# A change to a kernel

A Trainium2 kernel in raw Bass. Each change is traced through the code before it is run; then its result is given, and at the end why.

## The inputs

The reference program's inputs, by name, type and shape:

~~~text
x: float32 [128, 128, 64]
adj: float32 [128, 128, 128]
nodemask: float32 [128, 128]
L0_gnn_W1: float32 [128, 192]
L0_gnn_b1: float32 [192]
L0_gnn_W2: float32 [192, 64]
L0_gnn_b2: float32 [64]
L1_gnn_W0: float32 [64, 128]
L1_gnn_b0: float32 [128]
L1_gnn_W1: float32 [128, 128]
L1_gnn_b1: float32 [128]
L1_gnn_W2: float32 [128, 128]
L1_gnn_b2: float32 [128]
L1_gnn_Wout: float32 [128, 64]
L1_gnn_bout: float32 [64]
L2_gnn_weight: float32 [64, 64]
L2_gnn_bias: float32 [64]
L2_gnn_gamma: float32 [64]
L2_gnn_beta: float32 [64]
L3_gnn_t: float32 []
L3_gnn_W1: float32 [128, 64]
L3_gnn_b1: float32 [64]
L3_gnn_W2: float32 [64, 64]
L3_gnn_b2: float32 [64]
L3_gnn_E1: float32 [128, 64]
L3_gnn_be1: float32 [64]
L3_gnn_E2: float32 [64, 1]
L3_gnn_be2: float32 [1]
~~~

## The kernel

This version passes the check below. Parts that the changes do not touch are left out, as marked.

~~~python
import concourse.bass as bass
from concourse import mybir
from contextlib import ExitStack
F32 = mybir.dt.float32
F16 = mybir.dt.float16
I32 = mybir.dt.int32
ALU = mybir.AluOpType
ACT = mybir.ActivationFunctionType
AX = mybir.AxisListType
def gnn_stack_kernel(nc, a, out):
    B, N, F = a["x"].shape
    H = a["L0_gnn_W2"].shape[0]
# ... lines 13 to 28 left out
    XC = 512
    NXC = B * F // XC
    GX = XC // F
    ctx = ExitStack()
    with ctx:
        def sb(name, shape, dt=F32):
            return ctx.enter_context(nc.sbuf_tensor(name, shape, dt))
# ... lines 36 to 73 left out
        beta = sb("beta", [N, F])
# ... lines 75 to 85 left out
        var = sb("var", [N, B])
        dif = sb("dif", [N, B])
        msum = sb("msum", [N, B])
        std = sb("std", [N, B])
# ... lines 90 to 139 left out
        SLOT = (1, 2, 4, 5)
# ... lines 141 to 145 left out
        stat = acc[:, 2, GS * F:GS * F + 6 * F].rearrange("p (k f) -> p k f", f=F)
# ... lines 147 to 183 left out
        loads = [
# ... lines 185 to 190 left out
            (gamma[:, :], spread(a["L2_gnn_gamma"], F)), (beta[:, :], spread(a["L2_gnn_beta"], F)),
# ... lines 192 to 204 left out
        every = slice(0, B)
        halves = (slice(0, B // 2), slice(B // 2, B))
        most, last_ones = slice(0, 3 * B // 4), slice(3 * B // 4, B)
        def layernorm_std(act, n, cols=every):
            act.wait_ge(s_var64, n)
            nc.scalar.activation(std[:, cols], var[:, cols], ACT.Sqrt, bias=eps_col[:, 0:1], scale=1.0 / F)\
              .then_inc(s_std, 1)
        def layernorm_var(dve, n, cols=every):
            v = nc.vector
            m0, q0, m1, q1 = (bn6[:, cols, k] for k in (1, 2, 4, 5))
            v.tensor_tensor(msum[:, cols], m0, m1, ALU.add)
            v.tensor_tensor(dif[:, cols], m0, m1, ALU.subtract)
            v.tensor_tensor(var[:, cols], q0, q1, ALU.add).then_inc(s_lnstep, 1)
            dve.wait_ge(s_lnstep, 2 * n - 1)
            v.scalar_tensor_tensor(out=dif[:, cols], in0=dif[:, cols], scalar=F / 4.0, in1=dif[:, cols],
                                   op0=ALU.mult, op1=ALU.mult).then_inc(s_lnstep, 1)
            dve.wait_ge(s_lnstep, 2 * n)
            v.tensor_tensor(var[:, cols], var[:, cols], dif[:, cols], ALU.add).then_inc(s_var64, 1)
        def layernorm_rstd(dve, n, cols=every):
            v = nc.vector
            dve.wait_ge(s_std, n)
            v.reciprocal(rstd[:, cols], std[:, cols]).then_inc(s_rstd, 1)
            dve.wait_ge(s_rstd, n)
            v.scalar_tensor_tensor(out=nmr[:, cols], in0=msum[:, cols], scalar=-0.5, in1=rstd[:, cols],
                                   op0=ALU.mult, op1=ALU.mult).then_inc(s_ln, 1)
# ... lines 230 to 280 left out
        def unit(pair, first, count):
            return slots[:, pair * SU * SW:(pair + 1) * SU * SW].rearrange("p (t c) -> p t c", c=SW)[:, first:first + count, 0:H]
# ... lines 283 to 318 left out
        def pe_host_ranks(pe, g, p):
# ... lines 320 to 324 left out
            for q in range(GS):
                cols = slice(q * N, (q + 1) * N)
                nc.tensor.matmul(pA3[:, cols], rankT[:, cols], host[:, p, cols], start=False, stop=(q == GS - 1))
            for q in range(GS):
                cols = slice(q * N, (q + 1) * N)
                last = nc.tensor.matmul(pH[:, cols], host[:, p, cols], ident16[:, :], start=True, stop=True)
# ... lines 331 to 449 left out
        def act_rank(act, g, p, first, count):
            act.wait_ge(s_rank, g + 1)
            for t in range(first, first + count):
                last = nc.scalar.activation(rs[:, p, :, t, :], pA3[:, :].rearrange("p (q j) -> p q j", q=GS),
                                            ACT.Copy, bias=-float(t))
            if first + count == SC:
                last.then_inc(s_rs, 1)
        def act_rank_nodes(act, g):
            act.wait_ge(s_rkT, g + 1)
            act.wait_ge(s_first, g + 1)
            for q in range(GS):
                cols = slice(q * N, (q + 1) * N)
                last = nc.scalar.activation(rankT[:, cols], pA3[:, cols], ACT.Identity, bias=shift[:, q:q + 1])
# ... lines 463 to 510 left out
        def dve_rows(dve, g):
            v = nc.vector
            dve.wait_ge(s_dc, g + 1)
            v.scalar_tensor_tensor(out=over[:, :, :], in0=pSmall[:, 0:GS].unsqueeze(2).broadcast_to([N, GS, NC]),
                                   scalar=1.0 / SS, in1=cand[:, :].unsqueeze(1).broadcast_to([N, GS, NC]),
                                   op0=ALU.mult, op1=ALU.subtract).then_inc(s_nop, 1)
            v.tensor_scalar(degp[:, :], pSmall[:, 0:GS], float(SS - 1), None, ALU.add).then_inc(s_degp, 1)
            dve.wait_ge(s_nop, 9 * g + 1)
            v.tensor_scalar(rounded[:, :, :], over[:, :, :], 1.0 / SS, WHOLE, ALU.max, ALU.add).then_inc(s_nop, 1)
# ... lines 520 to 526 left out
        def dve_count_full(dve, g):
            v = nc.vector
            dve.wait_ge(s_nop, 9 * g + 3)
            v.tensor_reduce(nfull[:, :], over[:, :, :], AX.X, ALU.add).then_inc(s_nop, 1)
        def dve_own(dve, g):
            v = nc.vector
            dve.wait_ge(s_nop, 9 * g + 4)
            v.tensor_scalar(chunks[:, ds(g * GS, GS)], nfull[0:1, :], 1.0, None, ALU.add)
            v.tensor_scalar(own[:, :], nfull[:, :], float(SC), float(SC * MINC), ALU.mult, ALU.add).then_inc(s_nop, 1)
# ... lines 536 to 540 left out
        def dve_pieces(dve, g):
            v = nc.vector
            dve.wait_ge(s_nop, 9 * g + 6)
            v.tensor_scalar(least[:, :], left[:, :], float(SS - 1), -1.0, ALU.max, ALU.add).then_inc(s_nop, 1)
            dve.wait_ge(s_nop, 9 * g + 7)
            v.tensor_scalar(whole[:, :], least[:, :], 1.0 / SS, WHOLE, ALU.mult, ALU.add).then_inc(s_nop, 1)
            dve.wait_ge(s_nop, 9 * g + 8)
            v.tensor_scalar(pieces[:, :], whole[:, :], WHOLE, None, ALU.subtract).then_inc(s_pieces, 1)
        def dve_pads(dve, g, p):
            v = nc.vector
            dve.wait_ge(s_pieces, g + 1)
            v.scalar_tensor_tensor(out=pad[:, :], in0=pieces[:, :], scalar=-float(SS), in1=left[:, :],
                                   op0=ALU.mult, op1=ALU.add).then_inc(s_nop, 1)
        def dve_neg_pads(dve, g, p):
            v = nc.vector
            dve.wait_ge(s_nop, 9 * g + 9)
            v.tensor_scalar(neg_pad[:, p, :], pad[:, :], -float(SS - 1), 1.0 / SU, ALU.add, ALU.mult).then_inc(s_n, 1)
        def dve_first_rows(dve, g, p):
# ... lines 559 to 561 left out
            nc.vector.tensor_tensor(end[:, :], pSmall[:, 0:GS], pieces[:, :], ALU.add)
            nc.vector.scalar_tensor_tensor(out=shift[:, :], in0=pSmall[:, 0:GS], scalar=float(SS), in1=own[:, :],
                                           op0=ALU.mult, op1=ALU.subtract).then_inc(s_first, 1)
# ... lines 565 to 571 left out
        def dve_host_rows(dve, g, p):
            dve.wait_ge(s_from, g + 1)
            nc.vector.tensor_tensor(host[:, p, :], host[:, p, :], inside, ALU.mult).then_inc(s_host, 1)
# ... lines 575 to 587 left out
        def dve_half(k, q):
            sums = acc[:, q, :].rearrange("p (t h) -> p t h", t=SU)
            nc.vector.scalar_tensor_tensor(out=sums, in0=unit((q + k) % 2, 0, SU), scalar=0.0, in1=sums,
                                           op0=ALU.min, op1=ALU.add).then_inc(s_free[k], 1)
# ... lines 592 to 629 left out
        def dve_update(dve, b):
# ... lines 631 to 633 left out
            nc.vector.tensor_tensor(xb, pU, xb, ALU.add).then_inc(s_x0, 1)
# ... lines 635 to 641 left out
        def pool_sum(pool, b, g, q, total, first):
# ... lines 643 to 646 left out
            if not (known(b) and b == B - 1):
                pool.reg_add(first, total, 1)
                pool.wait_ge(s_D, first)
            else:
                pool.reg_add(first, total, B)
                pool.wait_ge(s_free[1], first)
            nc.gpsimd.tensor_tensor(acc[:, q, 0:2 * H], acc[:, q, 0:2 * H], acc[:, q, 2 * H:4 * H], ALU.add)
            shared = acc2[:, q % 2, :]
            nc.gpsimd.tensor_tensor(shared[:, 0:H], shared[:, 0:H], shared[:, H:2 * H], ALU.add).then_inc(s_half, 1)
            pool.wait_ge(s_half, b + 1)
            nc.gpsimd.tensor_tensor(hm2[:, q % 2, 0:H], shared[:, 0:H], shared[:, 2 * H:3 * H], ALU.add).then_inc(s_hm, 1)
        with nc.Block() as block:
# ... lines 659 to 730 left out
            def _(act):
# ... lines 732 to 734 left out
                nc.scalar.activation(std[:, 0:1], eps_col[:, 0:1], ACT.Sqrt)
# ... lines 736 to 786 left out
            def _(dve):
# ... lines 788 to 815 left out
                v.tensor_scalar(row_slots[0:1, :], row_i[0:1, :], -float(SS), None, ALU.mult)
                settled(v.tensor_scalar(cand[:, :], cand_i[:, :], float(SC) / SS, -1.0 / SS, ALU.mult, ALU.add))
# ... lines 818 to 827 left out
                settled(v.tensor_tensor(wac[0:F, 0:H], w1a[:, :], w1b[:, :], ALU.add))
                v.tensor_copy(wac[0:F, H:2 * H], w1b[:, :])
                settled(v.tensor_scalar(wac[:, 0:H], wac[:, 0:H], -1.0, None, ALU.mult))
# ... lines 831 to 839 left out
                settled(v.tensor_reduce(cnt_col[:, :], bank[1][:, 0:B], AX.X, ALU.add))
# ... lines 841 to 845 left out
                v.tensor_scalar(unscale[:, :], wexp[:, :], -(2.0 ** -8), None, ALU.mult)
                settled(v.reciprocal(wscale[:, :], wexp[:, :]))
                settled(v.tensor_scalar(wscale[:, :], wscale[:, :], 2.0 ** 8, None, ALU.mult))
                settled(v.tensor_scalar(wac[:, :], wac[:, :], wscale[0:F + 1, :], None, ALU.mult))
# ... lines 850 to 908 left out
            def _(pool):
# ... lines 910 to 937 left out
                first = pool.alloc_register("pool_next_difference")
# ... lines 939 to 941 left out
                def step(b, g, u, q, nxt, p, use):
                    if not (known(b) and b + 2 >= B):
                        pool_low(pool, b + 2, (q + 2) % GS)
                    pool_sum(pool, b, g, q, total, first)
# ... lines 946 to 970 left out
        with nc.Block() as block:
            @block.tensor
            def _(pe):
# ... lines 974 to 978 left out
                with pe.Fori(0, NI) as i:
                    for st in range(ST):
                        for u in range(2):
# ... lines 982 to 989 left out
                            for q in range(GS if st != 1 else 0):
                                cols = slice(q * N, (q + 1) * N)
                                if st == 0:
                                    last = nc.tensor.matmul(ps[0:F + 1, cols], h1[:, u, q, :],
                                                            adjT[:, ds((b0 + q) * N, N)], start=True, stop=True)
                                elif st in (3, 5):
                                    last = nc.tensor.matmul(ps[:, cols], msg[:, u, cols],
                                                            adjT[:, ds((b0 + q) * N, N)], start=True, stop=True)
                                elif st in (2, 4):
                                    w = l1w1 if st == 2 else l1w2
                                    last = nc.tensor.matmul(ps[:, cols], hid[:, u, cols], w[:, :], start=True, stop=True)
                                else:
                                    last = nc.tensor.matmul(ps[:, q * F:(q + 1) * F], hid[:, u, cols], l1wo[:, :],
# ... lines 1003 to 1030 left out
            def _(pool):
# ... lines 1032 to 1034 left out
                with pool.Fori(0, NI) as i:
                    for u in range(2):
                        pool.wait_ge(s_p1[u], ST * i + ST - 1)
                        adj_g = adjT[:, ds(grp(u, i) * GS * N, GS * N)].rearrange("p (q j) -> p q j", q=GS)
                        g.tensor_tensor(adj_g, adj_g, ident[:, :].unsqueeze(1).broadcast_to([N, GS, N]), ALU.add)
            @block.vector
            def _(dve):
# ... lines 1042 to 1047 left out
                def pair_stats(i, first, count):
                    for e in range(first, first + count):
                        last = stats(2 * GS * i + e)
                    return last
                def group_pair(i, before):
                    for st in (2, 4):
                        for u in range(2):
                            dve.wait_ge(s_p1[u], ST * i + st + 1)
                            bias = l1b1 if st == 2 else l1b2
                            nc.vector.tensor_tensor(
                                msg[:, u, :].rearrange("p (q d) -> p q d", q=GS),
                                l1_bank(u, st)[:, :].rearrange("p (q d) -> p q d", q=GS),
                                bias[:, :].unsqueeze(1).broadcast_to([N, GS, D1]), ALU.add).then_inc(s_c1[u], 1)
# ... lines 1061 to 1068 left out
                    for u in range(2):
                        dve.wait_ge(s_p1[u], ST * i + ST)
                        nc.vector.tensor_tensor(up3[u], l1_bank(u, ST - 1)[:, 0:GS * F].rearrange("p (q f) -> p q f", q=GS),
                                                l1bo[:, :].unsqueeze(1).broadcast_to([N, GS, F]), ALU.add)\
                          .then_inc(s_c1[u], 1)
                    for u in range(2):
                        dve.wait_ge(s_c1[u], ST * i + ST)
                        nc.vector.tensor_tensor(up3[u], up3[u],
                                                nm[:, ds(GS * grp(u, i), GS)].unsqueeze(2).broadcast_to([N, GS, F]),
                                                ALU.mult).then_inc(s_t1[u], 1)
                    for u in range(2):
                        xg = x[:, ds(GS * grp(u, i) * F, GS * F)]
                        dve.wait_ge(s_t1[u], 2 * i + 1)
                        nc.vector.tensor_tensor(xg, xg, upd[:, u, :], ALU.add).then_inc(s_t1[u], 1)
# ... lines 1083 to 1111 left out
        with nc.Block() as block:
            @block.tensor
            def _(pe):
                def neighbours(i, u):
                    pe.wait_ge(s_hn2[u], i + 1)
                    for q in range(GS):
                        odd = q % 2
                        first = (SLOT[q] - 1 + odd) * F
                        last = nc.tensor.matmul(bank[4 * u][:, (q // 2) * N:(q // 2 + 1) * N],
                                                hn[:, u, first:first + 2 * F],
# ... lines 1122 to 1144 left out
                    for q in range(GS):
                        norm_graph(s_hn2[u], u, GS * u, q, q == GS - 1)
                layernorm_std(act, 6, last_ones)
                act.wait_ge(s_ln, 6)
                with act.Fori(0, NI - 1) as i:
                    for u in range(2):
                        act.wait_ge(s_agg2[u], i + 1)
                        for q in range(GS):
                            norm_graph(s_hn2[u], u, GS * grp(u, i + 1), q, q == GS - 1)
            @block.vector
            def _(dve):
                v = nc.vector
                dve.wait_ge(s_bn1, NI)
                layernorm_var(dve, 6, last_ones)
                layernorm_rstd(dve, 6, last_ones)
                def copy_sums(i, u):
                    dve.wait_ge(s_agg2[u], i + 1)
                    v.tensor_copy(msg[:, u, 0:2 * N], bank[4 * u][:, 0:2 * N]).then_inc(s_aggs2[u], 1)
                def write_y(i, u):
                    b0 = GS * grp(u, i)
                    dve.wait_ge(s_lin2[u], i + 1)
                    v.tensor_tensor(y[:, ds(b0 * F, GS * F)].rearrange("p (q f) -> p q f", q=GS),
                                    bank[4 * u + 1][:, 0:GS * F].rearrange("p (q f) -> p q f", q=GS),
                                    l2b[:, :].unsqueeze(1).broadcast_to([N, GS, F]), ALU.add).then_inc(s_y2[u], 1)
                def stats_y(i, u):
                    b0 = GS * grp(u, i)
                    dve.wait_ge(s_y2[u], i + 1)
                    for q in range(GS):
                        last = v.bn_stats(bn6[:, ds(b0 + q, 1), :].rearrange("p a t -> p (a t)"),
                                          y[:, ds((b0 + q) * F, F)])
                    return last
                def pair(i):
                    for u in range(2):
                        ahead = following(i, u)
                        if ahead is not None:
                            copy_sums(*ahead)
                        before = preceding(i, u)
                        if before is not None:
                            stats_y(*before)
                        write_y(i, u)
                copy_sums(0, 0)
                pairs(dve, pair)
                stats_y(NI - 1, 1).then_inc(s_sq, 1)
                m0, q0, m1, q1 = (bn6[:, :, k] for k in (1, 2, 4, 5))
                dve.wait_ge(s_sq, 1)
                v.tensor_tensor(dif[:, :], m0, m0, ALU.mult)
                v.tensor_tensor(msum[:, :], m1, m1, ALU.mult)
                v.tensor_tensor(var[:, :], q0, q1, ALU.add).then_inc(s_sq, 1)
                dve.wait_ge(s_sq, 2)
                v.tensor_tensor(dif[:, :], dif[:, :], msum[:, :], ALU.add).then_inc(s_sq, 1)
                dve.wait_ge(s_sq, 3)
                v.scalar_tensor_tensor(out=ss[:, :], in0=dif[:, :], scalar=F / 2.0, in1=var[:, :],
                                       op0=ALU.mult, op1=ALU.add).then_inc(s_sq, 1)
        s_nrm = sem("row_norms_ready")
        s_y = [sem(f"y_chunk_normalised{k}") for k in range(2)]
        s_cutmask = sem("block_mask_step")
        s_ms = sem("y_masked_sums_made")
        s_blk = sem("own_blocks_cut")
        s_tot = sem("blocks_added_up")
        s_vb = sem("batchnorm_step")
        s_mean = sem("batchnorm_mean_ready")
        s_d = [sem(f"y_chunk_centred{k}") for k in range(2)]
        s_dq = sem("y_chunk_squared")
        s_dms = sem("y_square_chunk_summed")
        s_var = sem("batchnorm_std_ready")
        s_ya = sem("y_chunk_scaled")
        s_yb = sem("y_chunk_shifted")
        s_yc = sem("y_chunk_masked_relu")
        s_xn = sem("x_updated_layer2")
        s_bn2 = sem("layer3_stats_made")
        s_hn3 = [sem(f"l3_h_normalised{u}") for u in range(2)]
        s_agg3 = [sem(f"l3_neighbours_summed{u}") for u in range(2)]
        s_aggs3 = [sem(f"l3_neighbour_sums_copied{u}") for u in range(2)]
        s_lin3 = [sem(f"l3_hidden_made{u}") for u in range(2)]
        s_tanh = [sem(f"l3_tanh_made{u}") for u in range(2)]
        s_dh = [sem(f"l3_product_made{u}") for u in range(2)]
        s_xb = [sem(f"l3_x_with_bias_made{u}") for u in range(2)]
        s_new = [sem(f"l3_x_updated{u}") for u in range(2)]
        s_out = [sem(f"stored{u}") for u in range(2)]
        s_lnq = sem("l3_scales_step")
# ... lines 1225 to 1234 stand in the diff
        def xc(c):
            return x[:, ds(c * XC, XC)]
        def g3(ap):
            return ap.rearrange("p (g f) -> p g f", f=F)
        def per_graph(t, c):
# ... lines 1240 to 1250 stand in the diff
            v.tensor_tensor(xc(c), xc(c), yc(c), ALU.add).then_inc(s_xn, 1)
            dve.wait_ge(s_xn, c + 1)
# ... lines 1253 to 1265 stand in the diff
            dve.wait_ge(s_lnq, 6 * k + 1)
            v.tensor_scalar(var[:, cols], var[:, cols], 1.0 / F, EPS, ALU.mult, ALU.add)
            v.scalar_tensor_tensor(out=dif[:, cols], in0=dif[:, cols], scalar=0.25, in1=dif[:, cols],
                                   op0=ALU.mult, op1=ALU.mult).then_inc(s_lnq, 1)
            dve.wait_ge(s_lnq, 6 * k + 2)
# ... lines 1271 to 1277 stand in the diff
            dve.wait_ge(s_lnq, 6 * k + 4)
            v.tensor_tensor(error, error, var[:, cols], ALU.mult).then_inc(s_lnq, 1)
            dve.wait_ge(s_lnq, 6 * k + 5)
            v.scalar_tensor_tensor(out=rstd[:, cols], in0=error, scalar=1.5, in1=root, op0=ALU.add, op1=ALU.mult)             .then_inc(s_lnq, 1)
# ... lines 1282 to 1295 stand in the diff
                dve.wait_ge(s_agg3[u], i + 1)
                v.tensor_copy(msg[:, u, :], bank[4 * u][:, :]).then_inc(s_aggs3[u], 1)
            def update(i, u):
                if i > 0:
                    dve.wait_ge(s_out[u], 16 * i)
                v.tensor_tensor(upd[:, u, :].rearrange("p (q f) -> p q f", q=GS),
                                x[:, ds(GS * grp(u, i) * F, GS * F)].rearrange("p (q f) -> p q f", q=GS),
                                l3b2[:, :].unsqueeze(1).broadcast_to([N, GS, F]), ALU.add).then_inc(s_xb[u], 1)
                dve.wait_ge(s_dh[u], i + 1)
                dve.wait_ge(s_xb[u], i + 1)
# ... lines 1306 to 1318 stand in the diff
                if i > 0:
# ... lines 1320 to 1332 stand in the diff
                act.wait_ge(s_yb, c + 1)
                for b in range(c * GX + half * GX // 2, c * GX + (half + 1) * GX // 2):
                    yb = y[:, b * F:(b + 1) * F]
                    last = act.activation(yb, yb, ACT.Relu, scale=nm[:, b:b + 1])
                last.then_inc(s_yc, 1)
            def norm_group(i, u):
                if u == 0 and i % QC == 0:
                    act.wait_ge(s_ln3, i // QC + 1)
                for q in range(GS):
                    norm_graph(s_hn3[u], u, GS * grp(u, i), q, q == GS - 1)
            nc.scalar.activation(cnt_col[:, 0:1], eps_col[:, 0:1], ACT.Tanh)
            for c in range(LEAD - 1):
                masked_relu(c, 0)
                masked_relu(c, 1)
            norm_group(0, 0)
            norm_group(0, 1)
            masked_relu(LEAD - 1, 0)
            masked_relu(LEAD - 1, 1)
            for i in range(NI):
                for u in range(2):
                    if i + 1 < NI:
                        act.wait_ge(s_agg3[u], i + 1)
                        norm_group(i + 1, u)
                    act.wait_ge(s_lin3[u], i + 1)
                    nc.scalar.activation(hid[:, u, 0:2 * N], bank[4 * u + 1][:, 0:2 * N], ACT.Tanh,
                                         bias=l3b1[:, 0:1]).then_inc(s_tanh[u], 1)
                    if i + LEAD < NXC:
                        masked_relu(i + LEAD, u)
        def normalise(eng, ops, k):
            with eng.Fori(0, NXC // 2) as n:
                c = 2 * n + k
                ops.tensor_tensor(g3(yc(c)), g3(yc(c)), per_graph(ss, c), ALU.mult).then_inc(s_y[k], 1)
        def centre(eng, ops, k):
            with eng.Fori(0, NXC // 2) as n:
                c = 2 * n + k
                ops.tensor_tensor(g3(yc(c)), g3(yc(c)), per_feature(stat[:, 1, :]), ALU.subtract).then_inc(s_d[k], 1)
        with nc.Block() as block:
            @block.tensor
            def _(pe):
                for c in range(NXC):
                    pe.wait_ge(s_y[c % 2], c // 2 + 1)
                    last = nc.tensor.matmul(bank[0][0:GX, :], nm[:, c * GX:(c + 1) * GX], y[:, c * XC:(c + 1) * XC],
                                            start=(c == 0), stop=(c == NXC - 1))
                last.then_inc(s_ms, 1)
                pe.wait_ge(s_blk, 1)
                nc.tensor.matmul(bank[1][:, :], ones[0:GX, :], blk, start=True, stop=True).then_inc(s_tot, 1)
                for c in range(NXC):
                    pe.wait_ge(s_dq, c + 1)
                    nc.tensor.matmul(bank[2][0:GX, :], nm[:, c * GX:(c + 1) * GX], tmp[:, 2 + c % 2, :],
                                     start=(c == 0), stop=(c == NXC - 1)).then_inc(s_dms, 1)
                pe.wait_ge(s_blk, 2)
                nc.tensor.matmul(bank[3][:, :], ones[0:GX, :], blk, start=True, stop=True).then_inc(s_tot, 1)
                def neighbours(i, u):
                    pe.wait_ge(s_hn3[u], i + 1)
                    ps = bank[4 * u]
                    for q in range(GS):
                        odd = q % 2
                        first = (SLOT[q] - 1 + odd) * F
                        nc.tensor.matmul(ps[:, (q // 2) * N:(q // 2 + 1) * N], hn[:, u, first:first + 2 * F],
                                         adjT[:, ds((GS * grp(u, i) + q) * N, N)], start=(odd == 0), stop=(odd == 1))
                    for t in range(GS // 2):
                        first = SLOT[2 * t] * F
                        last = nc.tensor.transpose(ps[:, (2 + t) * N:(3 + t) * N], hn[:, u, first:first + 2 * F],
                                                   ident[:, :])
                    last.then_inc(s_agg3[u], 1)
                def hidden(i, u):
                    pe.wait_ge(s_aggs3[u], i + 1)
                    nc.tensor.matmul(bank[4 * u + 1][:, 0:2 * N], l3wb[:, :], msg[:, u, 0:2 * N], start=True, stop=False)
                    nc.tensor.matmul(bank[4 * u + 1][:, 0:2 * N], l3wa[:, :], msg[:, u, 2 * N:4 * N],
                                     start=False, stop=True).then_inc(s_lin3[u], 1)
                def product(i, u):
                    pe.wait_ge(s_tanh[u], i + 1)
                    if not (known(i) and i == 0):
                        pe.wait_ge(s_new[u], i)
                    for t in range(GS // 2):
                        last = nc.tensor.matmul(bank[4 * u + 2][:, t * 2 * F:(t + 1) * 2 * F],
                                                hid[:, u, t * N:(t + 1) * N], l3w2[:, :], start=True, stop=True)
                    last.then_inc(s_dh[u], 1)
                def pair(i):
                    for u in range(2):
                        ahead, behind = following(i, u), preceding(i, u)
                        if ahead is not None:
                            neighbours(*ahead)
                        hidden(i, u)
                        if behind is not None:
                            product(*behind)
                neighbours(0, 0)
                pairs(pe, pair)
                product(NI - 1, 1)
            @block.vector
            def _(dve):
                v = nc.vector
                steps = [0]
                def settled(ins):
                    steps[0] += 1
                    ins.then_inc(s_vb, 1)
                    dve.wait_ge(s_vb, steps[0])
                dve.wait_ge(s_nrm, 1)
                settled(v.tensor_scalar(ss[:, :], ss[:, :], 1e-12, None, ALU.max))
                settled(v.reciprocal(ss[:, :], ss[:, :]))
                normalise(dve, v, 0)
                dve.wait_ge(s_ms, 1)
                dve.wait_ge(s_cutmask, 3)
                v.tensor_tensor(blk, bank[0][0:GX, :], block_mask, ALU.mult).then_inc(s_blk, 1)
                dve.wait_ge(s_tot, 1)
                settled(v.tensor_reduce(stat[:, 0, :], bank[1][:, :].rearrange("p (g f) -> p f g", f=F), AX.X, ALU.add))
                v.tensor_scalar(stat[:, 1, :], stat[:, 0, :], rcnt[:, :], None, ALU.mult).then_inc(s_mean, 1)
                dve.wait_ge(s_mean, 1)
                centre(dve, v, 0)
                dve.wait_ge(s_dms, NXC)
                v.tensor_tensor(blk, bank[2][0:GX, :], block_mask, ALU.mult).then_inc(s_blk, 1)
                dve.wait_ge(s_tot, 2)
                settled(v.tensor_reduce(stat[:, 2, :], bank[3][:, :].rearrange("p (g f) -> p f g", f=F), AX.X, ALU.add))
                settled(v.tensor_scalar(stat[:, 3, :], stat[:, 2, :], rcnt[:, :], None, ALU.mult))
                dve.wait_ge(s_var, 1)
                settled(v.reciprocal(stat[:, 5, :], stat[:, 4, :]))
                settled(v.tensor_tensor(stat[:, 5, :], stat[:, 5, :], gamma[:, :], ALU.mult))
                fold_in(dve)
            @block.scalar
            def _(act):
                act.activation(ss[:, :], ss[:, :], ACT.Sqrt).then_inc(s_nrm, 1)
                for c in range(NXC):
                    act.wait_ge(s_d[c % 2], c // 2 + 1)
                    if c >= 2:
                        act.wait_ge(s_dms, c - 1)
                    act.activation(tmp[:, 2 + c % 2, :], yc(c), ACT.Square).then_inc(s_dq, 1)
                act.wait_ge(s_vb, 5)
                act.activation(stat[:, 4, :], stat[:, 3, :], ACT.Sqrt, bias=eps_col[:, 0:1]).then_inc(s_var, 1)
                fold_in_act(act)
            @block.gpsimd
            def _(pool):
                g = nc.gpsimd
                g.memset(block_mask, 1.0).then_inc(s_cutmask, 1)
                pool.wait_ge(s_cutmask, 1)
                g.affine_select(out=block_mask, in_=block_mask, compare_op=ALU.is_ge, fill=0.0,
                                base=0, pattern=[[1, XC]], channel_multiplier=-F).then_inc(s_cutmask, 1)
                pool.wait_ge(s_cutmask, 2)
                g.affine_select(out=block_mask, in_=block_mask, compare_op=ALU.is_ge, fill=0.0,
                                base=F - 1, pattern=[[-1, XC]], channel_multiplier=F).then_inc(s_cutmask, 1)
                pool.wait_ge(s_vb, 2)
# ... lines 1473 to 1479 stand in the diff
                    for u in range(2):
                        sp.wait_ge(s_new[u], i + 1)
                        sp.dma_start(out_v[:, ds(GS * grp(u, i), GS), :],
                                     upd[:, u, :].rearrange("p (q f) -> p q f", q=GS)).then_inc(s_out[u], 16)
                for u in range(2):
                    sp.wait_ge(s_out[u], 16 * NI)
_INS = ["x", "adj", "nodemask", "L0_gnn_W1", "L0_gnn_b1", "L0_gnn_W2", "L0_gnn_b2",
        "L1_gnn_W0", "L1_gnn_b0", "L1_gnn_W1", "L1_gnn_b1", "L1_gnn_W2", "L1_gnn_b2",
        "L1_gnn_Wout", "L1_gnn_bout", "L2_gnn_weight", "L2_gnn_bias", "L2_gnn_gamma",
        "L2_gnn_beta", "L3_gnn_W1", "L3_gnn_b1", "L3_gnn_W2", "L3_gnn_b2"]
_OUTS = [((128, 128, 64), "float32")]
def kernel(**inputs):
    import numpy as _np
    import concourse.bacc as _bacc
    from concourse import mybir as _mybir
    from concourse.bass_utils import run_bass_kernel_spmd as _run
    nc = _bacc.Bacc("TRN2", target_bir_lowering=False, num_devices=1)
    arrays, args = {}, {}
    for name in _INS:
        v = _np.ascontiguousarray(inputs[name])
        arrays[f"in_{name}_dram"] = v
        args[name] = nc.dram_tensor(f"in_{name}_dram", v.shape, _mybir.dt.from_np(v.dtype), kind="ExternalInput").ap()
    outs = [nc.dram_tensor(f"out_{i}_dram", s, _mybir.dt.from_np(_np.dtype(d)), kind="ExternalOutput").ap()
            for i, (s, d) in enumerate(_OUTS)]
    gnn_stack_kernel(nc, args, outs[0])
    r = _run(nc, [arrays], core_ids=[0])
    return r.results[0]["out_0_dram"]
~~~

## The check

Each version is built for the chip and then run in the instruction-level simulator with its race detector on. The run must end, and the outputs must be finite and agree with the reference within bounds. A version can fail by a data race, a semaphore race, a deadlock, NaN or inf, wrong values, a read of memory that it has not written, or a refusal by the build. The simulator fills memory that was never written with NaN and refuses most reads of bytes that still belong to an earlier tile.

## Change 1, to the kernel above

~~~diff
--- before.py
+++ after.py
@@ -1225,10 +1225,10 @@
         s_ln3 = sem("l3_scales_ready")
         s_minus = sem("minus_half_set")
         s_root = sem("inverse_root_estimated")
-        minus_half = sb("minus_half", [N, 4 * GX])
         LEAD = 6
-        QC = 4
-        QG = QC * GX
+        QC = 3
+        NB = (NXC + QC - 1) // QC
+        minus_half = sb("minus_half", [N, QC * GX])
         blk, block_mask = tmp[0:GX, 0, :], tmp[0:GX, 1, :]
         def yc(c):
             return y[:, ds(c * XC, XC)]
@@ -1240,11 +1240,11 @@
             return t[:, ds(c * GX, GX)].unsqueeze(2).broadcast_to([N, GX, F])
         def per_feature(t):
             return t.unsqueeze(1).broadcast_to([N, GX, F])
-        def scale_and_shift(dve, c):
-            v = nc.vector
-            v.tensor_tensor(g3(yc(c)), g3(yc(c)), per_feature(stat[:, 5, :]), ALU.mult).then_inc(s_ya, 1)
-            dve.wait_ge(s_ya, c + 1)
-            v.tensor_tensor(g3(yc(c)), g3(yc(c)), per_feature(beta[:, :]), ALU.add).then_inc(s_yb, 1)
+        def scale_chunk(c):
+            nc.vector.tensor_tensor(g3(yc(c)), g3(yc(c)), per_feature(stat[:, 5, :]), ALU.mult).then_inc(s_ya, 1)
+        def shift_chunk(pool, c):
+            pool.wait_ge(s_ya, c + 1)
+            nc.gpsimd.tensor_tensor(g3(yc(c)), g3(yc(c)), per_feature(beta[:, :]), ALU.add).then_inc(s_yb, 1)
         def add_to_x(dve, c):
             v = nc.vector
             dve.wait_ge(s_yc, 2 * c + 2)
@@ -1253,13 +1253,15 @@
             for e in range(GX):
                 last = stats(c * GX + e)
             last.then_inc(s_bn2, 1)
-            if c % QC == QC - 1:
+            if c % QC == QC - 1 or c == NXC - 1:
                 variances(dve, c // QC)
+        def batch(k):
+            return slice(k * QC * GX, min((k + 1) * QC, NXC) * GX)
         def variances(dve, k):
             v = nc.vector
-            cols = slice(k * QG, (k + 1) * QG)
+            cols = batch(k)
             m0, q0, m1, q1 = (bn6[:, cols, t] for t in (1, 2, 4, 5))
-            dve.wait_ge(s_bn2, QC * k + QC)
+            dve.wait_ge(s_bn2, min(QC * k + QC, NXC))
             v.tensor_tensor(msum[:, cols], m0, m1, ALU.add)
             v.tensor_tensor(var[:, cols], q0, q1, ALU.add)
             v.tensor_tensor(dif[:, cols], m0, m1, ALU.subtract).then_inc(s_lnq, 1)
@@ -1271,7 +1273,7 @@
             v.tensor_tensor(var[:, cols], var[:, cols], dif[:, cols], ALU.add).then_inc(s_lnq, 1)
         def scales(dve, k):
             v = nc.vector
-            cols = slice(k * QG, (k + 1) * QG)
+            cols = batch(k)
             root, error = std[:, cols], dif[:, cols]
             dve.wait_ge(s_root, k + 1)
             v.scalar_tensor_tensor(out=error, in0=root, scalar=-0.5, in1=root, op0=ALU.mult, op1=ALU.mult)             .then_inc(s_lnq, 1)
@@ -1282,14 +1284,22 @@
             dve.wait_ge(s_lnq, 6 * k + 6)
             v.scalar_tensor_tensor(out=nmr[:, cols], in0=msum[:, cols], scalar=-0.5, in1=rstd[:, cols],
                                    op0=ALU.mult, op1=ALU.mult).then_inc(s_ln3, 1)
-        def inverse_roots(pool):
+        def shifts_and_roots(pool):
             g = nc.gpsimd
+            def shifts(first, past):
+                for c in range(first, past):
+                    shift_chunk(pool, c)
+            def inverse_root(k):
+                cols = batch(k)
+                pool.wait_ge(s_lnq, 6 * k + 3)
+                g.tensor_tensor(std[:, cols], var[:, cols], minus_half[:, 0:cols.stop - cols.start], ALU.pow)\
+                 .then_inc(s_root, 1)
             g.memset(minus_half[:, :], -0.5).then_inc(s_minus, 1)
             pool.wait_ge(s_minus, 1)
-            for k in range(NXC // QC):
-                cols = slice(k * QG, (k + 1) * QG)
-                pool.wait_ge(s_lnq, 6 * k + 3)
-                g.tensor_tensor(std[:, cols], var[:, cols], minus_half[:, :], ALU.pow).then_inc(s_root, 1)
+            shifts(0, 6)
+            for k in range(NB):
+                inverse_root(k)
+                shifts(QC * k + 6, min(QC * k + QC + 6, NXC))
         def fold_in(dve):
             v = nc.vector
             def copy_sums(i, u):
@@ -1306,13 +1316,12 @@
                 v.tensor_tensor(upd[:, u, :], bank[4 * u + 2][:, 0:GS * F], upd[:, u, :], ALU.add)\
                  .then_inc(s_new[u], 1)
             for c in range(3):
-                scale_and_shift(dve, c)
+                scale_chunk(c)
             for c in range(LEAD - 1):
                 add_to_x(dve, c)
                 if c + 3 <= LEAD:
-                    scale_and_shift(dve, c + 3)
-                if c == QC - 1:
-                    scales(dve, 0)
+                    scale_chunk(c + 3)
+            scales(dve, 0)
             copy_sums(0, 0)
             for i in range(NI):
                 copy_sums(i, 1)
@@ -1320,13 +1329,13 @@
                     update(i - 1, 1)
                 if i + LEAD - 1 < NXC:
                     add_to_x(dve, i + LEAD - 1)
+                if (i + 2) % QC == 0 and (i + 2) // QC < NB:
+                    scales(dve, (i + 2) // QC)
                 if i + 1 < NI:
                     copy_sums(i + 1, 0)
                 update(i, 0)
-                if i + LEAD - 1 < NXC and (i + LEAD - 1) % QC == QC - 1:
-                    scales(dve, (i + LEAD - 1) // QC)
                 if i + LEAD + 1 < NXC:
-                    scale_and_shift(dve, i + LEAD + 1)
+                    scale_chunk(i + LEAD + 1)
             update(NI - 1, 1)
         def fold_in_act(act):
             def masked_relu(c, half):
@@ -1473,7 +1482,7 @@
                 normalise(pool, g, 1)
                 pool.wait_ge(s_mean, 1)
                 centre(pool, g, 1)
-                inverse_roots(pool)
+                shifts_and_roots(pool)
             @block.sync
             def _(sp):
                 with sp.Fori(0, NI) as i:
~~~

### Trace

1. Inventory, in diff order.
   - Hunk 1: QC goes 4 to 3, QG goes, NB is added, and `minus_half` becomes [N, QC * GX].
   - Hunk 2: `scale_and_shift` is split. `scale_chunk` stays on VectorE (s_ya); `shift_chunk` goes to GpSimd (waits s_ya, increments s_yb, reads `beta`).
   - Hunk 3: `variances` also fires at c == NXC - 1, with columns from `batch(k)` and a clamped s_bn2 wait.
   - Hunk 4: `scales` takes `batch(k)`.
   - Hunk 5: `inverse_roots` becomes `shifts_and_roots`, mixing shifts with pow (s_lnq, s_root, std, var).
   - Hunks 6 and 7: the VectorE order in `fold_in` moves; `scales(0)` follows the lead loop, and later `scales` sit right after `add_to_x`.
   - Hunk 8: GpSimd calls the new function.

2. Numbers. The output shape (128, 128, 64) gives B = 128, N = 128, F = 64. NXC = 128*64/512 = 16 and GX = 8. SLOT has four entries and a bank holds four N-wide blocks, so GS = 4; eight graphs per pair of groups gives NI = 16. NB = (16+2)//3 = 6. Batches 0 to 4 hold 24 columns and batch 5 is slice(120, 128), 8 columns. `minus_half` has 24 columns and is sliced to `cols.stop - cols.start`, so 24 or 8 both fit. It shrinks from 32 columns, so space is no concern.

3. Is the moved shift legal and ordered? Its operands are y and `beta`, both in SBUF, so GpSimd may touch them. `beta` is loaded in the first part under the same name and was already read for this add. VectorE writes chunk c and increments s_ya; `pool.wait_ge(s_ya, c + 1)` follows, and s_ya is counted by VectorE in chunk order. ScalarE then waits `s_yb, c + 1`, counted only by GpSimd in chunk order. `scale_chunk` starts after `s_dms, NXC`, which comes after every Square read and every centring. This handoff holds.

4. Does GpSimd supply the shifts in time? Its order is shifts 0..5, root 0, shifts 6..8, root 1, 9..11, root 2, 12..14, root 3, 15, root 4, root 5. Root 0 waits s_lnq >= 3, from `variances(0)` in add_to_x(2), which needs shifts 0..2 only. The lead loop needs chunks 0..4, all in the first six. VectorE's add_to_x(6) at i = 1 needs shift 6, behind root 0, long since possible. Root 1 waits for 9, given at i = 0 in add_to_x(5), and shift 9 comes behind it; add_to_x(9) is at i = 4. Root 2 waits for 15, given at i = 3; shift 12 is used at i = 7. Root 3 waits for 21, given at i = 6; shift 15 is used at i = 10. No cycle arises between the engines here.

5. Does the s_lnq count hold? It is incremented only on VectorE: `variances(k)` gives three increments and waits for 6k+1 and 6k+2 between them; `scales(k)` gives three more and waits for 6k+4, 6k+5, 6k+6. The absolute numbers require the order variances(0), scales(0), variances(1), scales(1), and so on.

6. First trips. variances(0) is at c = 2 in the lead loop: s_lnq = 3. `scales(dve, 0)` follows c = 4: s_lnq = 6. At i = 0, `add_to_x(dve, i + LEAD - 1)` is c = 5, 5 % 3 == 2, so variances(1): 7, 8, 9. At i = 1, (i+2) % 3 == 0 gives scales(1): 12. The order holds. ScalarE's norm_group(0) waits s_ln3 >= 1 from scales(0), and norm_group(3), issued at its i = 2, waits for 2 from scales(1); both are supplied.

7. Middle trips. i = 3: c = 8, variances(2), 15. i = 4: scales(2), 18. i = 6: c = 11, variances(3), 21. i = 7: scales(3), 24. i = 9: c = 14, 14 % 3 == 2, variances(4), 27. Each scales(k) falls one trip after variances(k) and two trips before variances(k+1).

8. The last batch is shorter, so does that spacing survive? At i = 10, i + LEAD - 1 = 15 < 16, so add_to_x(15) is issued. The new condition `c == NXC - 1` is true and calls `variances(dve, 15 // 3)`, that is k = 5, one trip after variances(4). In the loop body, `scales(dve, (i + 2) // QC)`, k = 4 at i = 10, stands after add_to_x. So variances(5) is issued before scales(4).

9. Values there: s_lnq is 27 on entry. The s_bn2 wait is min(18, 16) = 16, met by chunk 15's stats. msum, var and dif are issued, and the dif subtract raises s_lnq to 28. The next line is `dve.wait_ge(s_lnq, 6 * k + 1)`, which is 31. The missing three increments belong to scales(4), later on the same VectorE queue. GpSimd increments s_root, never s_lnq, and ScalarE does not touch it in the printed lines. VectorE therefore stops for good.

10. Consequences: root 4 on GpSimd waits for 27 and passes; root 5 waits for 33 and never passes. scales(4) never raises s_ln3 to 5, so ScalarE's norm_group(12) stops, as do TensorE and the stores behind `s_new`. These loops are Python `range` loops, so the order is fixed in the stream and no timing avoids it.

11. Could something fail earlier? Pow reads var and writes std in batch k while VectorE works on other columns; VectorE's read of std follows `s_root, k + 1`. scales(k) overwrites dif only after the third variance step has read it: s_root follows s_lnq 6k+3. Up to i = 10 every s_lnq wait matches one definite increment, so no race precedes the stop.

12. Weighing. The split and the slicing close. The ragged final batch inverts scales(4) and variances(5) on VectorE, which leaves a wait for 31 at a value of 28 on every schedule. The forecast is a hang.

Verdict before the run: it deadlocks (chance of passing: 2 in 100).

### Result

The version deadlocked.

~~~text
DeadlockException: Deadlock detected!
simulate(): machine quiescent with 43 timeline(s) still parked — deadlock:
  core 0 I-10306: parked on SemWait { wait: SyncWait { sync_type: semaphore, id: 212, ant_name: Some("l3_neighbour_sums_copied0"), wait_mode: sem_ge_reg, wait_value: None, wait_reg: Some("PE_tmp_10260") }, receive_overhead_ns: 29 }
  core 0 I-10584: parked on SemWait { wait: SyncWait { sync_type: semaphore, id: 229, ant_name: Some("inverse_root_estimated"), wait_mode: sem_ge_imm, wait_value: Some(2), wait_reg: None }, receive_overhead_ns: 7 }
  core 0 I-11143: parked on SemWait { wait: SyncWait { sync_type: semaphore, id: 227, ant_name: Some("l3_scales_ready"), wait_mode: sem_ge_imm, wait_value: Some(2), wait_reg: None }, receive_overhead_ns: 8 }
[cut]
~~~

## Trying a fix

The message, which is cut, parks VectorE at `inverse_root_estimated` >= 2, in `scales(1)`, and ScalarE at `l3_scales_ready` >= 2, behind it. TensorE waits for `l3_neighbour_sums_copied0` at an unprinted value. GpSimd issues shifts 6 to 8 before root 1, and shift 8 waits for s_ya >= 9. VectorE has scaled chunks 0 to 6 in the lead and 7 at i = 0; `scale_chunk(8)` ends trip 1, after `scales(1)`. The new shift bounds 6 close this cycle. Only shifts up to 3k + 4 may precede root k, so both bounds become 5, still covering the lead's chunks 0 to 4. Steps 8 and 9 hold a second fault: variances(5) precedes scales(4) at i = 10. Moving `scales` before `add_to_x` restores the s_lnq order.

~~~diff
--- before.py
+++ after.py
@@ -1297,8 +1297,8 @@
             g.memset(minus_half[:, :], -0.5).then_inc(s_minus, 1)
             pool.wait_ge(s_minus, 1)
-            shifts(0, 6)
+            shifts(0, 5)
             for k in range(NB):
                 inverse_root(k)
-                shifts(QC * k + 6, min(QC * k + QC + 6, NXC))
+                shifts(QC * k + 5, min(QC * k + QC + 5, NXC))
         def fold_in(dve):
             v = nc.vector
@@ -1328,8 +1328,8 @@
                 if i > 0:
                     update(i - 1, 1)
+                if (i + 2) % QC == 0 and (i + 2) // QC < NB:
+                    scales(dve, (i + 2) // QC)
                 if i + LEAD - 1 < NXC:
                     add_to_x(dve, i + LEAD - 1)
-                if (i + 2) % QC == 0 and (i + 2) // QC < NB:
-                    scales(dve, (i + 2) // QC)
                 if i + 1 < NI:
                     copy_sums(i + 1, 0)
~~~

Root 1 now follows shift 7, scaled at i = 0. In general root k needs chunk 3k + 4, scaled one trip before `scales(k)`. Shift 5 follows root 0 and is first needed after `scales(0)`. At i = 10 scales(4) brings s_lnq to 30, so variances(5) can reach 31 to 33. All sixteen shifts are still issued once. The remaining risk is a race or a stop that the early deadlock hid; the printed waits show none. Chance of passing: 92 in 100.

The patched version passed the check.

The pass confirms that the two mends together suffice; neither was tested alone, and the patched version was not run on a chip. The patch cures both. "Only shifts up to 3k + 4 may precede root k" is false for k = 0: chunks 0 to 6 are scaled before `scales(0)`. "In general root k needs chunk 3k + 4, scaled one trip before `scales(k)`" holds only for k = 1 to 3: root 0 needs chunk 4, scaled in the lead, and roots 4 and 5 need no chunk past 15. The split stays; the `s_root` wait now stands before `add_to_x`. With the bounds 6 kept, scaling chunks 8, 11 and 14 before `scales(1)`, `scales(2)` and `scales(3)` would also open the cycle; moving chunk 8 alone would leave the same cycle at `scales(2)`.

## Why change 1 failed

The rule comes from the code and from the Trainium skill's PSUM page: VectorE and GpSimd queues are strict FIFO, so neither engine can pass its blocked wait. A chip would hang too (not run). The kernel before the change shifted on VectorE, and its GpSimd roots waited only for `s_lnq`.

The second fault needs one queue only: absolute `s_lnq` counts fix the order variances(4), scales(4), variances(5). Before the change each `scales(k)` followed `variances(k)` in the same trip of its loop, so the order held.

The trace in hindsight. A deadlock came, but by another cause, nine trips earlier than forecast.

Step 4 decided wrongly: "No cycle arises between the engines here" is false. It checked `s_lnq` and the users of the shifts, but not what shift 8, ahead of root 1, needs from VectorE.

Step 6, "At i = 1 ... gives scales(1): 12" and "both are supplied": `s_lnq` stays at 9 and `s_ln3` at 1. Step 7's 15 to 27 are not reached. Steps 9, 10 and 12: the stop is not at 31 against 28, root 4 does not pass, and ScalarE stops at `norm_group(3)`, not 12. Step 12's "The split and the slicing close" is false for the split, which makes the cycle. Step 11 asks whether something could fail earlier but looks only for races up to i = 10, and so misses the stop at i = 1.

Step 8's order is true in the code: a second deadlock, which the run did not reach. The patched version lacks it, since `scales` now precedes `add_to_x`, and with it `variances`.

To carry over. When per-chunk work moves into another engine's queue ahead of a result the first engine waits for, find for each such result the last chunk queued before it, and check that the first engine issues that chunk's producer before its wait.
